# A change to a kernel

A Trainium2 kernel in raw Bass. Each change is traced through the code before it is run; then its result is given, and at the end why.

## The inputs

The reference program's inputs, by name, type and shape:

~~~text
x: float32 [8, 512, 256]
ctx_1024: float32 [8, 512, 256]
L0_attn_Wk: float32 [128, 256]
L0_attn_bk: float32 [128]
L0_attn_Wv: float32 [128, 256]
L0_attn_bv: float32 [128]
L0_attn_Wq: float32 [128, 256]
L0_attn_bq: float32 [128]
L0_attn_Wo: float32 [256, 128]
L0_attn_bo: float32 [256]
L0_xattn_w_q: float32 [256, 256]
L0_xattn_b_q: float32 [256]
L0_xattn_w_k: float32 [256, 256]
L0_xattn_b_k: float32 [256]
L0_xattn_w_v: float32 [256, 256]
L0_xattn_b_v: float32 [256]
L0_xattn_w_o: float32 [256, 256]
L0_xattn_b_o: float32 [256]
L0_ffn_W_qkv: float32 [256, 768]
L0_ffn_b_qkv: float32 [768]
L0_ffn_W_gate: float32 [256, 8]
L0_ffn_b_gate: float32 [8]
L0_ffn_W_experts: float32 [8, 256, 256]
L0_ffn_b_experts: float32 [8, 256]
~~~

## The kernel

This version passes the check below. Parts that the changes do not touch are left out, as marked.

~~~python
from contextlib import ExitStack
import concourse.bass as bass
from concourse import mybir
F32 = mybir.dt.float32
I32 = mybir.dt.int32
F32R = mybir.dt.float32r
ALU = mybir.AluOpType
ACT = mybir.ActivationFunctionType
AX_X = mybir.AxisListType.X
P = 128
B, T, D = 8, 512, 256
DC = D // P
TB = T // P
MEM = 128
H, HD = 16, 16
G, HG = 4, 4
E = 8
TERMS = 3
ROWS = TERMS * HD
VW = HD + 4
SHIFT = 2
SIDES = 2
PAIRS = H // SIDES
HALF = PAIRS // DC
RING = 3
Q_PART = (0, 0, 1)
K_PART = (0, 1, 0)
EPS = 1e-5
DECAY, RATE = 0.99, 0.01
A_AT = [0, 512, 896, 1152]
PHASES = [("C", 0)] + [ph for n in range(B - 1) for ph in (("C", n + 1), ("S", n))] + [("S", B - 1)]
PHASE = {ph: p for p, ph in enumerate(PHASES)}
SLOTS = G * TB
MAX_LEAD = 6
GROUPS = G * len(PHASES)
LIN_FIRST = {"q1": (-23, 0), "k1": (-23, 1), "v1": (-22, 0), "s0": (-22, 1), "s1": (-21, 0), "s23": (-21, 1),
             "o1": (-20, 0), "y01": (-19, 0), "y23": (-19, 1), "kc0": (-18, 0), "cv0": (-18, 0), "x0": (-17, 1),
             "x1": (-16, 0), "qc0": (-15, 0), "cv1": (-15, 1), "kc1": (-14, 0), "qc1": (-14, 1),
             "stats01": (-19, 1), "stats23": (-18, 0), "aggr": (-18, 0), "root": (-18, 0), "apply01": (-18, 0),
             "apply23": (-18, 0),
             "x_bias": (-21, 0), "x1_bias": (-17, 0), "load_xT": (-21, 1), "load_x": (-13, 1), "load_ctx": (-12, 0)}
LIN_SECOND = {"q1": (-13, 0), "k1": (-13, 1), "v1": (-12, 0), "s0": (-6, 1), "s1": (-5, 1), "s23": (-4, 1),
              "o1": (-3, 1), "y01": (-1, 1), "y23": (0, 1), "kc0": (2, 1), "x0": (4, 0), "x1": (5, 0), "qc0": (6, 1),
              "cv0": (5, 1), "cv1": (7, 1), "kc1": (9, 1), "qc1": (10, 1),
              "stats01": (0, 0), "stats23": (1, 0), "aggr": (1, 0), "root": (1, 1), "apply01": (2, 0), "apply23": (2, 1),
              "x_bias": (-4, 0), "x1_bias": (24, 0), "load_xT": (-11, 0), "load_x": (3, 0), "load_ctx": (12, 0)}
LIN_THIRD = {"q1": (-37, 1), "k1": (-36, 1), "v1": (-35, 1), "s0": (-34, 0), "s1": (-33, 0), "s23": (-32, 0),
             "o1": (-31, 0), "y01": (-28, 0), "y23": (-25, 0), "x_bias": (-29, 0)}
LIN = {"q1": (-36, 1), "k1": (-35, 1), "v1": (-34, 1), "s0": (-27, 0), "s1": (-25, 0), "s23": (-24, 0),
       "o1": (-23, 1), "y01": (-21, 0), "y23": (-20, 0), "x0": (-17, 0), "x1": (-16, 0), "kc0": (-14, 1),
       "qc0": (-13, 1), "cv0": (-9, 1), "cv1": (-8, 1), "kc1": (-6, 1), "qc1": (-5, 1),
       "stats01": (-20, 0), "stats23": (-19, 0), "aggr": (-19, 1), "root": (-18, 0), "apply01": (-18, 1),
       "apply23": (-17, 0),
       "x_bias": (-27, 0), "x1_bias": (7, 0), "load_xT": (-33, 0), "load_x": (-17, 1), "load_ctx": (-1, 0)}
MID_LONG = {"hT0": (19, 0), "hT1": (20, 0), "cy0": (21, 1), "cy1": (22, 1), "x2T0": (27, 0), "x2T1": (28, 0),
            "gate": (29, 0), "combT": (32, 0), "be0": (33, 0), "be1": (36, 0), "k3c0": (34, 1), "q3c0": (35, 1),
            "v3a": (38, 1), "v3b": (39, 1), "k3c1": (42, 1), "q3c1": (43, 1),
            "stats01": (22, 1), "stats23": (23, 1), "aggr": (24, 0), "root": (24, 1), "apply01": (25, 1),
            "apply23": (26, 0), "g_exp": (30, 0), "choose": (30, 1)}
MID_SHORT = {"hT0": (18, 0), "hT1": (18, 1), "cy0": (19, 0), "cy1": (19, 1), "x2T0": (21, 0), "x2T1": (21, 1),
             "k3c0": (22, 0), "q3c0": (22, 1), "gate": (24, 0), "k3c1": (27, 1), "q3c1": (28, 1), "v3a": (29, 1),
             "v3b": (31, 1), "combT": (32, 0), "be0": (33, 0), "be1": (36, 0),
             "stats01": (20, 0), "stats23": (20, 0), "aggr": (20, 0), "root": (20, 1), "apply01": (21, 0),
             "apply23": (21, 0), "g_exp": (25, 0), "choose": (25, 0)}
LAST = {"sum": (3, 0), "stats01": (4, 0), "stats23": (4, 1), "aggr": (5, 0), "root": (5, 1), "apply01": (7, 0),
        "apply23": (8, 0), "out": (9, 0)}
MOE_LONG = [(s, 1) for s in (31, 32, 33, 36, 37, 40, 44, 45, 46, 47, 48, 49, 52)] + [(55, 0), (56, 0), (57, 1)]
MOE_FIRST = [(25, 1), (26, 1), (27, 0), (28, 0), (29, 0), (30, 1), (31, 0), (32, 1), (33, 0), (33, 1), (36, 1), (37, 0),
             (39, 0), (40, 0), (41, 0), (41, 1)]
MOE_LAST_BUT_ONE = [(s, 1) for s in (31, 32, 33, 36, 37, 40, 41)] + [(44, 0)] + \
                   [(s, 1) for s in (44, 45, 46, 47, 48, 49)] + [(52, 0), (52, 1)]
MOE_LAST = [(s, 1) for s in (25, 26, 30)] + [(s, 1) for s in range(32, 45)]
MOE_ENTRIES = TB * E // 2 + 2
UNITS_LIN = ("q1", "k1", "v1", "s0", "s1", "s23", "o1", "y01", "y23", "x0", "x1", "kc0", "qc0", "cv0", "cv1", "kc1", "qc1")
UNITS_MID = ("hT0", "hT1", "cy0", "cy1", "x2T0", "x2T1", "k3c0", "q3c0", "gate", "k3c1", "q3c1", "v3a", "v3b",
             "combT", "be0", "be1")
FIRST_HALF, LAST_HALF = 2 * -23, 2 * (SLOTS * len(PHASES) + 10)
def start_of(kind, n):
    return SLOTS * PHASE[kind, n]
def lin_table(n):
    return LIN_FIRST if n == 0 else LIN_SECOND if n == 1 else {**LIN, **LIN_THIRD} if n == 2 else LIN
def lin_at(task, n):
    slot, half = lin_table(n)[task]
    return 2 * (slot + (start_of("C", n) if n >= 2 else 0)) + half
def mid_at(task, n):
    slot, half = (MID_SHORT if n in (0, B - 1) else MID_LONG)[task]
    return 2 * (slot + start_of("C", n)) + half
def last_at(task, n):
    slot, half = LAST[task]
    return 2 * (slot + start_of("S", n) + SLOTS) + half
def moe_at(n, k):
    table = MOE_FIRST if n == 0 else MOE_LAST if n == B - 1 else MOE_LAST_BUT_ONE if n == B - 2 else MOE_LONG
    slot, half = table[k]
    return 2 * (slot + start_of("C", n)) + half
def heads_slot(g):
    return 4 * g + (5 if g in (G * PHASE["C", n] + G - 1 for n in (0, B - 1)) else 6)
# ... lines 97 to 113 left out
UNITS = plan_units()
ORDER = [unit for t in sorted(UNITS) for unit in UNITS[t]]
PLACE = {unit: u for u, unit in enumerate(ORDER)}
SPLITS = ("kc0", "kc1", "qc0", "qc1", "k3c0", "k3c1", "q3c0", "q3c1")
def own_signal(task):
    return task in SPLITS or task in ("be0", "be1", "shift", "heads", "gate") or task.startswith("moe")
TAKEN = {unit: sum(not own_signal(ORDER[v][0]) for v in range(u % 2, u + 1, 2)) for u, unit in enumerate(ORDER)}
ENTRY = {}
# ... lines 122 to 160 left out
OTHERS = plan_others()
FIRST = ("wq1", "wk1", "bq1", "bk1")
EARLY = ("wv1", "bv1", "decay", "wo1", "bo1", "ident")
def head_tile(i):
    g, n = i // (HG * TB), i % (HG * TB)
    return g, n // (TB * SIDES), n // SIDES % TB, n % SIDES
def decoder(nc, x, xT, ctxT, w, out):
    with ExitStack() as ctx:
        def sb(name, shape, dt=F32):
            return ctx.enter_context(nc.sbuf_tensor(name, shape, dt))
        def sem(name):
            return ctx.enter_context(nc.semaphore(name))
        W = {name: sb("w_" + name, list(ap.shape)) for name, ap in w.items() if name != "we"}
# ... lines 174 to 177 left out
        xT_s = sb("xT_s", [P, DC, T])
# ... lines 179 to 183 left out
        v1 = lin[:, 1280:1280 + TB * MEM].rearrange("p (n m) -> p n m", n=TB)
# ... lines 185 to 187 left out
        x1 = sb("x1", [P, TB, D])
# ... lines 189 to 192 left out
        part = {n: sb(n + "_parts", [P, 2, T]) for n in "qk"}
        qs = sb("qs", [P, RING, HALF, T])
        ks = sb("ks", [P, RING, HALF, T])
        v2 = [sb(f"v2_{n}", [P, TB, H * VW + 32 - VW]) for n in range(2)]
        probs = sb("probs", [P, 3, SIDES, T])
        oT = sb("oT", [P, T])
        heads = sb("heads", [P, TB, D])
        maxes = sb("maxes", [P, 2, HG * TB])
        shift_n = sb("shift_n", [P, 2, SIDES, SHIFT, HG // SIDES * TB])
        shift_r = sb("shift_r", [SHIFT * HG * TB, 2, P])
        rsum = sb("rsum", [P, 2, TB, HG])
# ... lines 204 to 222 left out
                    x2[:].rearrange("p k n d -> p (k n d)"))
        sc = ctx.enter_context(nc.psum_tensor("sc", [P, SIDES, 512], F32))
        mx = ctx.enter_context(nc.psum_tensor("mx", [P, 3, 512], F32))
        ms = ctx.enter_context(nc.psum_tensor("ms", [P, 2, 512], F32))
        op = ctx.enter_context(nc.psum_tensor("op", [P, 512], F32))
        w_first, w_in, w_late, we_in = sem("w_first"), sem("w_in"), sem("w_late"), sem("we_in")
        scaled, we_cut, fills = sem("scaled"), sem("we_cut"), sem("fills")
        x_in, xT_in, ctx_in, y_out = sem("x_in"), sem("xT_in"), sem("ctx_in"), sem("y_out")
        stack_in = {"k": sem("stack_k_in"), "q": sem("stack_q_in")}
        shift_in = [sem(f"shift_in{n}") for n in range(2)]
        ms_t = [sem(f"ms_t{n}") for n in range(2)]
        ms_out = [sem(f"ms_out{n}") for n in range(2)]
        max_t, max_out = sem("max_t"), sem("max_out")
        score, exp_out, pv, oT_out = sem("score"), sem("exp_out"), sem("pv"), sem("oT_out")
        part_high = {"k": sem("k_high"), "q": sem("q_high")}
        part_low = {"k": sem("k_low"), "q": sem("q_low")}
        shift_cut, shift_out = sem("shift_cut"), sem("shift_out")
        rs, heads_out = sem("rs"), sem("heads_out")
        res_out = [sem(f"res_out{k}") for k in range(3)]
        ln_step = [sem(f"ln_step{k}") for k in range(3)]
        ln_out = [sem(f"ln_out{k}") for k in range(3)]
        xb_out, x1b_out, x2_low = sem("xb_out"), sem("x1b_out"), sem("x2_low")
        g_step, g_exp = sem("g_step"), sem("g_exp")
        moe_out, acc = sem("moe_out"), sem("acc")
        LN_STEPS = (12, 12, 10)
        G_STEPS = 12
        LATE = tuple(n for n in w if n not in FIRST + EARLY and n != "we")
        block = ctx.enter_context(nc.Block())
        def unit_bank(unit):
            return ms[:, PLACE[unit] % 2, :]
        def wait_unit(eng, *unit):
            eng.wait_ge(ms_t[PLACE[unit] % 2], PLACE[unit] // 2 + 1)
        def wait_unit_out(eng, task, n):
            if task in SPLITS:
                eng.wait_ge(part_low[task[0]], half_stack(task, n) + 1)
            elif task in ("be0", "be1") or task.startswith("moe"):
                eng.wait_ge(moe_out, 2 * ENTRY[task, n] + 2)
            elif task == "shift":
                eng.wait_ge(shift_out, n + 1)
            elif task == "heads":
                eng.wait_ge(heads_out, n + 1)
            elif task == "gate":
                eng.wait_ge(g_step, G_STEPS * n + 1)
            else:
                eng.wait_ge(ms_out[PLACE[task, n] % 2], TAKEN[task, n])
        def half_stack(task, n):
            return 2 * PHASE["S" if "3" in task else "C", n] + int(task[-1])
        def stack_of(g):
            return 2 * (g // G) + g % G // 2
        @block.sync
        def _(sp):
            def load(name, n):
                if name == "load_xT":
                    if n >= 1:
                        wait_unit(sp, "v1", n - 1)
                    sp.dma_start(xT_s[:], xT[n:n + 1].rearrange("o (c p) t -> p (o c) t", p=P)).then_inc(xT_in, 16)
                elif name == "load_x":
                    if n >= 1:
                        sp.wait_ge(ln_out[0], TB * n)
                    sp.dma_start(x_s[:], x[n:n + 1].rearrange("o (n p) d -> p (o n) d", p=P)).then_inc(x_in, 16)
                else:
                    if n >= 1:
                        wait_unit(sp, "kc1", n - 1)
                        wait_unit(sp, "cv1", n - 1)
                    sp.dma_start(ctxT_s[:], ctxT[n:n + 1].rearrange("o (c p) t -> p (o c) t", p=P)).then_inc(ctx_in, 16)
            def stack(name, e):
                dst, which = (ks, K_PART) if name == "k" else (qs, Q_PART)
                sp.wait_ge(part_low[name], e + 1)
                if e == 0:
                    sp.wait_ge(fills, 5)
                if e >= RING:
                    sp.wait_ge(score, 2 * 8 * (e - RING + 1))
                    sp.wait_ge(max_t, 32 * (e - RING + 1))
                for side in range(SIDES):
                    for r in range(TERMS):
                        at = 64 * side + HD * r
                        sp.dma_start(dst[at:at + HD, e % RING, :, :],
                                     part[name][64 * side:64 * side + 64, which[r], :]).then_inc(stack_in[name], 16)
            def shift(g):
                sp.wait_ge(shift_out, g + 1)
                wide = HG // SIDES
                first = wide * (g % 2)
                for side in range(SIDES):
                    at = 64 * side + ROWS
                    rows = SHIFT * wide * TB
                    sp.dma_start(qs[at:at + SHIFT, stack_of(g) % RING, first:first + wide, :]
                                 .rearrange("a h (n t) -> a (h n) t", n=TB),
                                 shift_r[rows * side:rows * side + rows, g % 2, :]).then_inc(shift_in[g % 2], 16)
            def output(n):
                if n + 1 < B:
                    sp.wait_ge(ln_out[2], TB * (n + 1))
                    sp.dma_start(out[n:n + 1].rearrange("o (n p) d -> p (o n) d", p=P), x2[:, n % 2, :, :]).then_inc(y_out, 16)
                else:
                    for h in range(2):
                        sp.wait_ge(ln_out[2], TB * n + 2 * h + 2)
                        sp.dma_start(out[n:n + 1, 2 * h * P:2 * h * P + 2 * P].rearrange("o (n p) d -> p (o n) d", p=P),
                                     x2[:, n % 2, 2 * h:2 * h + 2, :]).then_inc(y_out, 16)
            sp.dma_start(W["wq1"][:], w["wq1"]).then_inc(w_first, 16)
            load("load_xT", 0)
            sp.dma_start(W["wk1"][:], w["wk1"]).then_inc(w_first, 16)
            sp.dma_start(W["decay"][:], w["decay"]).then_inc(w_in, 16)
            load("load_x", 0)
            load("load_ctx", 0)
            for name in LATE:
                sp.dma_start(W[name][:], w[name]).then_inc(w_late, 16)
            for c in range(DC):
                sp.dma_start(we_stage[c], w["we"][:, c, :]).then_inc(we_in, 16)
            for t in range(FIRST_HALF, LAST_HALF + 1):
                for task, n in OTHERS["sp"][t]:
                    if task == "shift":
                        shift(n)
                    elif task in ("stack_k", "stack_q"):
                        stack(task[-1], n)
                    elif task == "out":
                        output(n)
                    else:
                        load(task, n)
            sp.wait_ge(y_out, 16 * (B + 1))
        @block.tensor
        def _(pe):
            def mm(dst, lhsT, rhs, first, last):
                return nc.tensor.matmul(dst, lhsT, rhs, start=first, stop=last, skip_group_check=True)
            def project(dst, wt, src, cols):
                for c in range(DC):
                    last = mm(dst, wt[:, c, cols], src[:, c, :], c == 0, c == DC - 1)
                return last
            def project_rows(bank, width, src, wt, cols, blocks):
                for j, t in enumerate(blocks):
                    for c in range(DC):
                        last = mm(bank[:, j * width:(j + 1) * width], src[:, c, t * P:(t + 1) * P], wt[:, c, cols],
                                  c == 0, c == DC - 1)
                return last
            def transpose_rows(bank, src, c):
                for t in range(TB):
                    last = nc.tensor.transpose(bank[:, t * P:(t + 1) * P], src[:, t, c * P:(c + 1) * P], ident[:])
                return last
            def unit(task, n):
                u = PLACE[task, n]
                bank = ms[:, u % 2, :]
                if u >= 2:
                    wait_unit_out(pe, *ORDER[u - 2])
                if task in ("q1", "k1"):
                    pe.wait_ge(xT_in, 16 * (n + 1))
                    last = project(bank, W["w" + task], xT_s, slice(0, MEM))
                elif task == "v1":
                    pe.wait_ge(xT_in, 16 * (n + 1))
                    last = project_rows(bank, MEM, xT_s, W["wv1"], slice(0, MEM), range(TB))
                elif task in ("s0", "s1", "s23"):
                    wait_unit_out(pe, "q1", n)
                    wait_unit_out(pe, "k1", n)
                    at = 0
                    for i in map(int, task[1:]):
                        last = mm(bank[:, at:at + T - i * P], k1T[:, i * P:i * P + P], q1T[:, i * P:T], True, True)
                        at += T - i * P
                elif task == "o1":
                    wait_unit_out(pe, "v1", n)
                    for name in ("s0", "s1", "s23"):
                        wait_unit_out(pe, name, n)
                    for i in range(TB):
                        last = mm(bank[:, i * P:T], v1[:, i, :], a1[:, A_AT[i]:A_AT[i] + T - i * P], i == 0, i == TB - 1)
                elif task in ("y01", "y23"):
                    wait_unit_out(pe, "o1", n)
                    for j, t in enumerate(map(int, task[1:])):
                        last = mm(bank[:, j * D:j * D + D], o1T[:, t * P:t * P + P], W["wo1"][:], True, True)
                elif task in ("x0", "x1"):
                    pe.wait_ge(ln_out[0], TB * (n + 1))
                    last = transpose_rows(bank, x1, int(task[1]))
                elif task in ("kc0", "kc1"):
                    c = int(task[2])
                    pe.wait_ge(ctx_in, 16 * (n + 1))
                    last = project(bank, W["wk2"], ctxT_s, slice(c * P, c * P + P))
                elif task in ("qc0", "qc1"):
                    c = int(task[2])
                    wait_unit_out(pe, "x0", n)
                    wait_unit_out(pe, "x1", n)
                    last = project(bank, W["wq2"], x1T, slice(c * P, c * P + P))
                elif task in ("cv0", "cv1"):
# ... lines 400 to 445 left out
                else:
                    k = int(task[3:])
                    t, pair = k // (E // 2), k % (E // 2)
                    pe.wait_ge(x2_low, DC * (n + 1))
                    if n == 0:
                        pe.wait_ge(we_cut, 2 * DC)
                    for m, (i, j) in enumerate(((0, 0), (1, 0), (0, 1))):
                        for c in range(DC):
                            last = mm(bank, x2T_part[i][:, c, t * P:t * P + P].bitcast(F32R),
                                      we_part[j][:, c, 2 * pair * D:2 * pair * D + 2 * D].bitcast(F32R),
                                      m == 0 and c == 0, m == 2 and c == DC - 1)
                last.then_inc(ms_t[u % 2], 1)
            def max_tiles(i):
                g, pair, t, _ = head_tile(i)
                e = stack_of(g)
                if i % 32 == 0:
                    for name in "kq":
                        pe.wait_ge(stack_in[name], 16 * TERMS * SIDES * (e + 1))
                if i >= 2:
                    pe.wait_ge(max_out, i - 1)
                for side in range(SIDES):
                    at = 64 * side
                    mm(mx[:, (i + side) % 3, :], qs[at:at + ROWS, e % RING, 2 * (g % 2) + pair, t * P:t * P + P].bitcast(F32R),
                       ks[at:at + ROWS, e % RING, 2 * (g % 2) + pair, :].bitcast(F32R), True, True).then_inc(max_t, 1)
            def scores(s, h):
                g, kb = s // TB, s % TB
                e = stack_of(g)
                if 2 * s + h >= 1:
                    pe.wait_ge(exp_out, 2 * s + h)
                if kb == 0 and h == 0:
                    pe.wait_ge(shift_in[g % 2], 16 * SIDES * (g // 2 + 1))
                for side in range(SIDES):
                    at = 64 * side
                    last = mm(sc[:, side, :],
                              ks[at:at + ROWS + SHIFT, e % RING, 2 * (g % 2) + h, kb * P:kb * P + P].bitcast(F32R),
                              qs[at:at + ROWS + SHIFT, e % RING, 2 * (g % 2) + h, :].bitcast(F32R), True, True)
                last.then_inc(score, 1)
            def values(s):
                g, kb = s // TB, s % TB
                p = g // G
                pe.wait_ge(exp_out, 2 * s + 2)
                if s % SLOTS == 0:
                    layer, n = PHASES[p]
                    for name in ("cv0", "cv1") if layer == "C" else ("v3a", "v3b"):
                        wait_unit_out(pe, name, n)
                if kb == 0 and g >= 1:
                    pe.wait_ge(oT_out, g)
                for j in range(HG):
                    at = (HG * (g % G) + j) * VW
                    last = mm(op[32 * j:32 * j + 32, :], v2[p % 2][:, kb, at:at + 32],
                              probs[:, (2 * s + j // 2) % 3, j % 2, :], kb == 0, kb == TB - 1)
                last.then_inc(pv, 1)
            pe.wait_ge(w_first, 16 * len(FIRST))
            for t in range(FIRST_HALF, LAST_HALF + 1):
                s, h = t // 2, t % 2
                if t == lin_at("v1", 0):
                    pe.wait_ge(w_in, 16 * len(EARLY))
                if t == lin_at("kc0", 0):
                    pe.wait_ge(w_late, 16 * len(LATE))
                    pe.wait_ge(scaled, 4)
                if 0 <= s < SLOTS * len(PHASES):
                    scores(s, h)
                if 0 <= s + MAX_LEAD < SLOTS * len(PHASES):
                    max_tiles(4 * (s + MAX_LEAD) + 2 * h)
                if h == 0 and 1 <= s <= SLOTS * len(PHASES):
                    if s == 1:
                        pe.wait_ge(fills, 5)
                    values(s - 1)
                if h == 1:
                    for task, n in UNITS[t - 1] + UNITS[t]:
                        unit(task, n)
        @block.scalar
        def _(act):
            def copy(dst, src, bias=None):
                if bias is None:
                    return nc.scalar.activation(dst, src, ACT.Copy)
                return nc.scalar.activation(dst, src, ACT.Identity, bias=bias, scale=1.0)
            def high(task, n):
                name, c = task[0], int(task[-1])
                e = half_stack(task, n)
                bias = {"kc": W["bk2"], "qc": bq2, "k3": W["bk3"], "q3": bq3}[task[0:2]]
                if e >= 1:
                    act.wait_ge(stack_in[name], 16 * TERMS * SIDES * e)
                wait_unit(act, task, n)
                copy(part[name][:, 0, :].bitcast(F32R), unit_bank((task, n)), bias[:, c:c + 1]).then_inc(part_high[name], 1)
            def take_out(task, n):
                bank = unit_bank((task, n))
                done = ms_out[PLACE[task, n] % 2]
                if task in ("q1", "k1"):
                    if n >= 1:
                        wait_unit(act, "qc1", n - 1)
                    wait_unit(act, task, n)
                    copy(q1T if task == "q1" else k1T, bank, W["b" + task][:, 0:1]).then_inc(done, 1)
                elif task == "o1":
                    wait_unit(act, task, n)
                    copy(o1T[:], bank).then_inc(done, 1)
                elif task in ("x0", "x1"):
                    wait_unit(act, task, n)
                    copy(x1T[:, int(task[1]), :], bank).then_inc(done, 1)
                elif task in ("hT0", "hT1"):
                    wait_unit(act, task, n)
                    copy(headsT[:, int(task[2]), :], bank).then_inc(done, 1)
                elif task in ("x2T0", "x2T1"):
                    c = int(task[3])
                    wait_unit(act, task, n)
                    copy(x2T[:, c, :], bank)
                    copy(x2T_part[0][:, c, :].bitcast(F32R), bank).then_inc(done, 1)
                elif task == "combT":
                    wait_unit(act, task, n)
                    copy(combT, bank[0:E, :]).then_inc(done, 1)
                elif task in ("be0", "be1"):
                    k = ENTRY[task, n]
                    wait_unit(act, task, n)
                    if k >= 2:
                        act.wait_ge(acc, 2 * (k - 1))
                    copy(moe[:, k % 2, :], bank).then_inc(moe_out, 2)
                elif task.startswith("moe"):
                    k = ENTRY[task, n]
                    t, pair = int(task[3:]) // (E // 2), int(task[3:]) % (E // 2)
                    wait_unit(act, task, n)
                    act.wait_ge(g_step, G_STEPS * (n + 1))
                    if k >= 2:
                        act.wait_ge(acc, 2 * (k - 1))
                    for j in range(2):
                        e = 2 * pair + j
                        nc.scalar.activation(moe[:, k % 2, j * D:j * D + D], bank[:, j * D:j * D + D], ACT.Copy,
                                             scale=comb[:, t, e:e + 1]).then_inc(moe_out, 1)
            def exps(s, h):
                act.wait_ge(score, 2 * s + h + 1)
                if s - 1 + h >= 1:
                    act.wait_ge(pv, s - 1 + h)
                nc.scalar.activation(probs[:, (2 * s + h) % 3, :, :], sc[:], ACT.Exp).then_inc(exp_out, 1)
            def other(task, k, n):
                if task == "oT":
                    act.wait_ge(pv, TB * (k + 1))
                    if k >= 1:
                        wait_unit(act, "heads", k - 1)
                    copy(oT[:], op[:]).then_inc(oT_out, 1)
                elif task in ("apply01", "apply23"):
                    src, dst = ((x_s, x1), (x1b, x2[:, n % 2]))[k]
                    if k == 0 and n >= 1:
                        act.wait_ge(x1b_out, n)
                    if k == 1 and n == 0:
                        act.wait_ge(we_cut, 2 * DC)
                    if k == 1 and n >= 2:
                        act.wait_ge(y_out, 16 * (n - 1))
                    act.wait_ge(ln_step[k], LN_STEPS[k] * (n + 1))
                    for t in (0, 1) if task == "apply01" else (2, 3):
                        nc.scalar.activation(dst[:, t, :], src[:, t, :], ACT.Identity, bias=drop[:, k, t:t + 1],
                                             scale=rstd[:, k, t:t + 1]).then_inc(ln_out[k], 1)
                else:
                    act.wait_ge(g_step, G_STEPS * n + 3)
                    nc.scalar.activation(g_e[:], g_l[:], ACT.Exp).then_inc(g_exp, 1)
# ... lines 599 to 604 left out
            for t in range(FIRST_HALF, LAST_HALF + 1):
                s, h = t // 2, t % 2
                if t == lin_at("y01", 0):
                    act.wait_ge(w_late, 16 * len(LATE))
                    nc.scalar.mul(bq2[:], W["bq2"][:], HD ** -0.5).then_inc(scaled, 1)
                    nc.scalar.mul(bq3[:], W["bq3"][:], HD ** -0.5).then_inc(scaled, 1)
                    nc.scalar.mul(W["wq2"][:], W["wq2"][:], HD ** -0.5).then_inc(scaled, 1)
                    nc.scalar.mul(W["wqkv3"][:, :, 0:D], W["wqkv3"][:, :, 0:D], HD ** -0.5).then_inc(scaled, 1)
                    act.wait_ge(scaled, 4)
                if t == 2 * -12:
                    act.wait_ge(we_in, 16 * DC)
                    for c in range(DC):
                        copy(we_part[0][:, c, :].bitcast(F32R), we_stage[c]).then_inc(we_cut, 1)
                if t == 0:
                    act.wait_ge(we_cut, 2 * DC)
                if 0 <= s < SLOTS * len(PHASES):
                    exps(s, h)
                for task, n in UNITS.get(t - 1, []):
                    if task in SPLITS:
                        high(task, n)
                    else:
                        take_out(task, n)
                for task, k, n in OTHERS["act"][t]:
                    other(task, k, n)
        @block.vector
        def _(dve):
            def low(task, n):
                name, c = task[0], int(task[-1])
                e = half_stack(task, n)
                bias = {"kc": W["bk2"], "qc": bq2, "k3": W["bk3"], "q3": bq3}[task[0:2]]
                dve.wait_ge(part_high[name], e + 1)
                nc.vector.scalar_tensor_tensor(out=part[name][:, 1, :].bitcast(F32R), in0=unit_bank((task, n)),
                                               scalar=bias[:, c:c + 1], in1=part[name][:, 0, :], op0=ALU.add,
                                               op1=ALU.subtract).then_inc(part_low[name], 1)
            def values_in(dst, task, n, h, bias):
                return nc.vector.tensor_tensor(
                    dst[:, 2 * h:2 * h + 2, 0:H * VW].rearrange("p n (h d) -> p n h d", h=H)[:, :, :, 0:HD],
                    unit_bank((task, n)).rearrange("p (n h d) -> p n h d", n=2, h=H),
                    bias[:].rearrange("p (o h d) -> p o h d", o=1, h=H).broadcast_to([P, 2, H, HD]), ALU.add)
            def take_out(task, n):
                bank = unit_bank((task, n))
                done = ms_out[PLACE[task, n] % 2]
                if task in SPLITS:
                    low(task, n)
                elif task == "v1":
                    wait_unit(dve, task, n)
                    nc.vector.tensor_tensor(v1, bank.rearrange("p (n m) -> p n m", n=TB),
                                            W["bv1"][:].rearrange("p (o m) -> p o m", o=1).broadcast_to([P, TB, MEM]),
                                            ALU.add).then_inc(done, 1)
                elif task in ("s0", "s1", "s23"):
                    wait_unit(dve, task, n)
                    at = 0
                    for i in map(int, task[1:]):
                        wide = T - i * P
                        last = nc.vector.tensor_tensor(a1[:, A_AT[i]:A_AT[i] + wide], bank[:, at:at + wide],
                                                       W["decay"][:, 0:wide], ALU.mult)
                        at += wide
                    last.then_inc(done, 1)
                elif task in ("y01", "y23"):
                    h = int(task == "y23")
                    dve.wait_ge(xb_out, n + 1)
                    wait_unit(dve, task, n)
                    nc.vector.tensor_tensor(x_s[:, 2 * h:2 * h + 2, :], bank.rearrange("p (n d) -> p n d", n=2),
                                            x_s[:, 2 * h:2 * h + 2, :], ALU.add).then_inc(done, 1)
                elif task in ("cy0", "cy1"):
                    h = int(task[2])
                    dve.wait_ge(x1b_out, n + 1)
                    wait_unit(dve, task, n)
                    nc.vector.tensor_tensor(x1b[:, 2 * h:2 * h + 2, :], bank.rearrange("p (n d) -> p n d", n=2),
                                            x1b[:, 2 * h:2 * h + 2, :], ALU.add).then_inc(done, 1)
                elif task in ("cv0", "cv1", "v3a", "v3b"):
                    layer, h, bias = ("C", int(task[2]), "bv2") if task[0] == "c" else ("S", int(task == "v3b"), "bv3")
                    p = PHASE[layer, n]
# ... lines 678 to 681 left out
                elif task == "shift":
                    if n >= 2:
                        dve.wait_ge(shift_in[n % 2], 16 * SIDES * (n // 2))
                    wait_unit(dve, task, n)
                    nc.vector.tensor_copy(shift_r[:, n % 2, :], bank[0:SHIFT * HG * TB, 0:P]).then_inc(shift_out, 1)
                elif task == "heads":
                    p, g = n // G, n % G
# ... lines 689 to 691 left out
                    v = bank.rearrange("p (n h d) -> p n h d", n=TB, h=HG)
                    nc.vector.reciprocal(rsum[:, n % 2], v[:, :, :, HD]).then_inc(rs, 1)
                    dve.wait_ge(rs, n + 1)
                    nc.vector.tensor_tensor(heads[:, :, g * HG * HD:(g + 1) * HG * HD].rearrange("p n (h d) -> p n h d", h=HG),
# ... lines 696 to 698 left out
                elif task == "gate":
# ... lines 700 to 704 left out
                    dve.wait_ge(g_step, G_STEPS * n + 1)
                    nc.vector.tensor_reduce(g_m[:], g_p[:], AX_X, ALU.max).then_inc(g_step, 1)
                    dve.wait_ge(g_step, G_STEPS * n + 2)
                    nc.vector.tensor_tensor(g_l[:], g_p[:], g_m[:].rearrange("p (n o) -> p n o", o=1).broadcast_to(wide),
                                            ALU.subtract).then_inc(g_step, 1)
            def max_tile(i):
# ... lines 711 to 713 left out
                dve.wait_ge(max_t, i + 1)
                nc.vector.tensor_reduce(maxes[:, g % 2, at:at + 1], mx[:, i % 3, :], AX_X, ALU.max).then_inc(max_out, 1)
                if i % size == size - 1:
                    m = maxes[:, g % 2, :].rearrange("p (s m) -> p s m", s=SIDES)
# ... lines 718 to 726 left out
            def norm(task, k, n):
                src = (x_s, x1b, x2[:, n % 2])[k]
                step, base = ln_step[k], LN_STEPS[k] * n
                if task in ("stats01", "stats23"):
# ... lines 731 to 737 left out
                    for t in (2 * h, 2 * h + 1):
                        nc.vector.bn_stats(stats[:, k, t, :], src[:, t, :]).then_inc(step, 1)
                else:
                    dve.wait_ge(step, base + TB)
                    for t in range(TB):
                        nc.vector.bn_aggr(mv[:, k, t, :], stats[:, k, t, :]).then_inc(step, 1)
            def last_norm(task, n):
                if task == "sum":
                    dve.wait_ge(acc, 2 * MOE_ENTRIES * (n + 1))
                    dve.wait_ge(heads_out, G * (PHASE["S", n] + 1))
                    for h in range(2):
                        nc.vector.tensor_tensor(x2[:, n % 2, 2 * h:2 * h + 2, :], heads[:, 2 * h:2 * h + 2, :],
                                                x2[:, n % 2, 2 * h:2 * h + 2, :], ALU.add).then_inc(res_out[2], 1)
                else:
                    dve.wait_ge(ln_step[2], LN_STEPS[2] * (n + 1))
                    for t in (0, 1) if task == "apply01" else (2, 3):
                        nc.vector.tensor_scalar(x2[:, n % 2, t, :], x2[:, n % 2, t, :], mv[:, 2, t, 0:1], rstd[:, 2, t:t + 1],
                                                ALU.subtract, ALU.mult).then_inc(ln_out[2], 1)
            def choose(n):
                def g_wait(k):
                    dve.wait_ge(g_step, G_STEPS * n + k)
                wide = [P, TB, E]
                dve.wait_ge(g_exp, n + 1)
                nc.vector.tensor_reduce(g_s[:, 0, :], g_e[:], AX_X, ALU.add).then_inc(g_step, 1)
                g_wait(4)
                nc.vector.reciprocal(g_s[:, 1, :], g_s[:, 0, :]).then_inc(g_step, 1)
                g_wait(5)
                nc.vector.tensor_tensor(g_p[:], g_e[:],
                                        g_s[:, 1, :].rearrange("p (n o) -> p n o", o=1).broadcast_to(wide),
                                        ALU.mult).then_inc(g_step, 1)
                g_wait(6)
                mine = g_p[:].rearrange("p n (e o) -> p n e o", o=1).broadcast_to([P, TB, E, E])
                theirs = g_p[:].rearrange("p n (o e) -> p n o e", o=1).broadcast_to([P, TB, E, E])
                nc.vector.tensor_tensor(above[:], theirs, mine, ALU.is_gt).then_inc(g_step, 1)
                nc.vector.tensor_tensor(tied[:], theirs, mine, ALU.is_equal).then_inc(g_step, 1)
                g_wait(8)
                earlier = W["earlier"][:].rearrange("p (o m) -> p o m", o=1).broadcast_to([P, TB, E * E])
                nc.vector.tensor_tensor(tied[:].rearrange("p n e m -> p n (e m)"),
                                        tied[:].rearrange("p n e m -> p n (e m)"), earlier, ALU.mult) \
                    .then_inc(g_step, 1)
                g_wait(9)
                nc.vector.tensor_tensor(above[:], above[:], tied[:], ALU.add).then_inc(g_step, 1)
                g_wait(10)
                nc.vector.tensor_reduce(rank[:], above[:], AX_X, ALU.add).then_inc(g_step, 1)
                g_wait(11)
                if n >= 1:
                    dve.wait_ge(moe_out, 2 * MOE_ENTRIES * n)
                nc.vector.scalar_tensor_tensor(out=comb[:], in0=rank[:], scalar=2.0, in1=g_p[:],
                                               op0=ALU.is_lt, op1=ALU.mult).then_inc(g_step, 1)
            for side in range(SIDES):
                nc.vector.memset(ks[64 * side + 32:64 * side + 64, :, :, :], 1.0).then_inc(fills, 1)
            dve.wait_ge(w_in, 16 * len(EARLY))
            dve.wait_ge(fills, 5)
            for t in range(FIRST_HALF, LAST_HALF + 1):
                s, h = t // 2, t % 2
                if t == lin_at("kc0", 0) + 1:
                    dve.wait_ge(w_late, 16 * len(LATE))
                if 0 <= s + MAX_LEAD < SLOTS * len(PHASES):
                    for side in range(SIDES):
                        max_tile(4 * (s + MAX_LEAD) + 2 * h + side)
                for task, n in UNITS.get(t - 1, []):
                    take_out(task, n)
                for task, k, n in OTHERS["dve"][t]:
                    if task == "choose":
                        choose(n)
                    elif task in ("sum", "apply01", "apply23"):
                        last_norm(task, n)
                    else:
                        norm(task, k, n)
        @block.gpsimd
        def _(pool):
            def norm(task, k, n):
# ... lines 810 to 816 left out
                elif task == "root":
# ... lines 818 to 822 left out
                    if k < 2:
                        nc.gpsimd.tensor_scalar(less[:, k, :], mv[:, k, :, 0], -1.0, None, ALU.mult).then_inc(step, 1)
                        pool.wait_ge(step, base + 11)
                        nc.gpsimd.tensor_tensor(drop[:, k, :], less[:, k, :], rstd[:, k, :], ALU.mult).then_inc(step, 1)
                else:
                    pool.wait_ge(step, base + LN_STEPS[k])
                    for t in (0, 1) if task == "apply01" else (2, 3):
                        nc.gpsimd.tensor_scalar(x2[:, n % 2, t, :], x2[:, n % 2, t, :], mv[:, 2, t, 0:1], rstd[:, 2, t:t + 1],
                                                ALU.subtract, ALU.mult).then_inc(ln_out[2], 1)
            def other(task, n):
                if task == "x_bias":
                    pool.wait_ge(x_in, 16 * (n + 1))
                    nc.gpsimd.tensor_tensor(x_s[:], x_s[:],
                                            W["bo1"][:].rearrange("p (o d) -> p o d", o=1).broadcast_to([P, TB, D]),
                                            ALU.add).then_inc(xb_out, 1)
                elif task == "x1_bias":
                    pool.wait_ge(ln_out[0], TB * (n + 1))
                    if n >= 1:
                        pool.wait_ge(ln_out[1], TB * n)
                    nc.gpsimd.tensor_tensor(x1b[:], x1[:],
                                            W["bo2"][:].rearrange("p (o d) -> p o d", o=1).broadcast_to([P, TB, D]),
                                            ALU.add).then_inc(x1b_out, 1)
                elif task in ("x2_low0", "x2_low1"):
                    c = int(task[-1])
                    wait_unit_out(pool, f"x2T{c}", n)
                    nc.gpsimd.tensor_tensor(x2T_part[1][:, c, :].bitcast(F32R), x2T[:, c, :], x2T_part[0][:, c, :],
                                            ALU.subtract).then_inc(x2_low, 1)
                elif task in ("be0", "be1"):
                    k, h = ENTRY[task, n], int(task[2])
                    pool.wait_ge(moe_out, 2 * k + 2)
                    if k >= 1:
                        pool.wait_ge(acc, 2 * k)
                    nc.gpsimd.tensor_tensor(x2[:, n % 2, 2 * h:2 * h + 2, :], x2[:, n % 2, 2 * h:2 * h + 2, :],
                                            moe[:, k % 2, :].rearrange("p (n d) -> p n d", n=2), ALU.add).then_inc(acc, 2)
                else:
                    k, t = ENTRY[task, n], int(task[3:]) // (E // 2)
                    for j in range(2):
                        pool.wait_ge(moe_out, 2 * k + j + 1)
                        if k + j >= 1:
                            pool.wait_ge(acc, 2 * k + j)
                        nc.gpsimd.tensor_tensor(x2[:, n % 2, t, :], x2[:, n % 2, t, :], moe[:, k % 2, j * D:j * D + D],
                                                ALU.add).then_inc(acc, 1)
            nc.gpsimd.memset(power[:], -0.5).then_inc(fills, 1)
            for n in range(2):
                nc.gpsimd.memset(v2[n][:], 1.0).then_inc(fills, 1)
            pool.wait_ge(w_in, 16 * len(EARLY))
            pool.wait_ge(fills, 5)
            for t in range(FIRST_HALF, LAST_HALF + 1):
                if t == lin_at("x1_bias", 0):
# ... lines 872 to 882 left out
def by_chunk(a):
    return a.reshape(DC, P, -1).transpose(1, 0, 2)
def head_rows(a):
    return a.reshape(DC, H // DC // SIDES, SIDES, HD, -1).transpose(0, 2, 3, 1, 4).reshape(D, -1)
def kernel(**inputs):
# ... lines 888 to 890 left out
    def arr(name):
        return np.asarray(inputs[name])
    def rows(a):
        return np.broadcast_to(a.reshape(1, -1), (P, a.size))
# ... lines 895 to 920 left out
    ap = {n: nc.dram_tensor(n, a.shape, F32, kind="ExternalInput").ap() for n, a in arrays.items()}
    out = nc.dram_tensor("out_0", x.shape, F32, kind="ExternalOutput").ap()
# ... lines 923 to 926 left out
~~~

## The check

Each version is built for the chip and then run in the instruction-level simulator with its race detector on. The run must end, and the outputs must be finite and agree with the reference within bounds. A version can fail by a data race, a semaphore race, a deadlock, NaN or inf, wrong values, a read of memory that it has not written, or a refusal by the build. The simulator fills memory that was never written with NaN and refuses most reads of bytes that still belong to an earlier tile.

## Change 1, to the kernel above

~~~diff
--- before.py
+++ after.py
@@ -35,11 +35,11 @@
 GROUPS = G * len(PHASES)
 LIN_FIRST = {"q1": (-23, 0), "k1": (-23, 1), "v1": (-22, 0), "s0": (-22, 1), "s1": (-21, 0), "s23": (-21, 1),
              "o1": (-20, 0), "y01": (-19, 0), "y23": (-19, 1), "kc0": (-18, 0), "cv0": (-18, 0), "x0": (-17, 1),
-             "x1": (-16, 0), "qc0": (-15, 0), "cv1": (-15, 1), "kc1": (-14, 0), "qc1": (-14, 1),
+             "x1": (-16, 0), "qc0": (-15, 0), "cv1": (-15, 1), "kc1": (-14, 1), "qc1": (-13, 0),
              "stats01": (-19, 1), "stats23": (-18, 0), "aggr": (-18, 0), "root": (-18, 0), "apply01": (-18, 0),
              "apply23": (-18, 0),
-             "x_bias": (-21, 0), "x1_bias": (-17, 0), "load_xT": (-21, 1), "load_x": (-13, 1), "load_ctx": (-12, 0)}
-LIN_SECOND = {"q1": (-13, 0), "k1": (-13, 1), "v1": (-12, 0), "s0": (-6, 1), "s1": (-5, 1), "s23": (-4, 1),
+             "x_bias": (-21, 0), "x1_bias": (-17, 0), "load_xT": (-21, 1), "load_x": (-12, 0), "load_ctx": (-12, 0)}
+LIN_SECOND = {"q1": (-13, 1), "k1": (-12, 0), "v1": (-14, 0), "s0": (-6, 1), "s1": (-5, 1), "s23": (-4, 1),
               "o1": (-3, 1), "y01": (-1, 1), "y23": (0, 1), "kc0": (2, 1), "x0": (4, 0), "x1": (5, 0), "qc0": (6, 1),
               "cv0": (5, 1), "cv1": (7, 1), "kc1": (9, 1), "qc1": (10, 1),
               "stats01": (0, 0), "stats23": (1, 0), "aggr": (1, 0), "root": (1, 1), "apply01": (2, 0), "apply23": (2, 1),
@@ -241,7 +241,7 @@
         res_out = [sem(f"res_out{k}") for k in range(3)]
         ln_step = [sem(f"ln_step{k}") for k in range(3)]
         ln_out = [sem(f"ln_out{k}") for k in range(3)]
-        xb_out, x1b_out, x2_low = sem("xb_out"), sem("x1b_out"), sem("x2_low")
+        zeros, xb_out, x1b_out, x2_low = sem("zeros"), sem("xb_out"), sem("x1b_out"), sem("x2_low")
         g_step, g_exp = sem("g_step"), sem("g_exp")
         moe_out, acc = sem("moe_out"), sem("acc")
         LN_STEPS = (12, 12, 10)
@@ -274,6 +274,7 @@
             def load(name, n):
                 if name == "load_xT":
                     if n >= 1:
+                        wait_unit(sp, "k1", n - 1)
                         wait_unit(sp, "v1", n - 1)
                     sp.dma_start(xT_s[:], xT[n:n + 1].rearrange("o (c p) t -> p (o c) t", p=P)).then_inc(xT_in, 16)
                 elif name == "load_x":
@@ -293,7 +294,7 @@
                 if e >= RING:
                     sp.wait_ge(score, 2 * 8 * (e - RING + 1))
                     sp.wait_ge(max_t, 32 * (e - RING + 1))
-                for side in range(SIDES):
+                for side in range(SIDES if (name, e) != ("q", 0) else 1):
                     for r in range(TERMS):
                         at = 64 * side + HD * r
                         sp.dma_start(dst[at:at + HD, e % RING, :, :],
@@ -342,6 +343,9 @@
         def _(pe):
             def mm(dst, lhsT, rhs, first, last):
                 return nc.tensor.matmul(dst, lhsT, rhs, start=first, stop=last, skip_group_check=True)
+            def busy(times, wide):
+                for _ in range(times):
+                    mm(op[:, 0:wide], oT[:, 0:P], oT[:, 0:wide], True, True)
             def project(dst, wt, src, cols):
                 for c in range(DC):
                     last = mm(dst, wt[:, c, cols], src[:, c, :], c == 0, c == DC - 1)
@@ -495,9 +499,15 @@
                     last = mm(op[32 * j:32 * j + 32, :], v2[p % 2][:, kb, at:at + 32],
                               probs[:, (2 * s + j // 2) % 3, j % 2, :], kb == 0, kb == TB - 1)
                 last.then_inc(pv, 1)
+            pe.wait_ge(zeros, 1)
+            busy(3, T)
             pe.wait_ge(w_first, 16 * len(FIRST))
             for t in range(FIRST_HALF, LAST_HALF + 1):
                 s, h = t // 2, t % 2
+                if t == lin_at("x0", 0):
+                    busy(3, T)
+                if -MAX_LEAD <= s < 0 and not (h == 1 and UNITS[t - 1] + UNITS[t]):
+                    busy(1, T // 2)
                 if t == lin_at("v1", 0):
                     pe.wait_ge(w_in, 16 * len(EARLY))
                 if t == lin_at("kc0", 0):
@@ -626,6 +636,12 @@
                         take_out(task, n)
                 for task, k, n in OTHERS["act"][t]:
                     other(task, k, n)
+                if t == lin_at("qc0", 0) + 1:
+                    act.wait_ge(fills, 5)
+                    act.wait_ge(part_low["q"], 1)
+                    for i in range(TERMS):
+                        act.dma_start(qs[64 + HD * i:64 + HD * i + HD, 0, :, :],
+                                      part["q"][64:128, Q_PART[i], :]).then_inc(stack_in["q"], 16)
         @block.vector
         def _(dve):
             def low(task, n):
@@ -784,6 +800,7 @@
                     dve.wait_ge(moe_out, 2 * MOE_ENTRIES * n)
                 nc.vector.scalar_tensor_tensor(out=comb[:], in0=rank[:], scalar=2.0, in1=g_p[:],
                                                op0=ALU.is_lt, op1=ALU.mult).then_inc(g_step, 1)
+            nc.vector.memset(oT[:], 0.0).then_inc(zeros, 1)
             for side in range(SIDES):
                 nc.vector.memset(ks[64 * side + 32:64 * side + 64, :, :, :], 1.0).then_inc(fills, 1)
             dve.wait_ge(w_in, 16 * len(EARLY))
~~~

### Trace

1. The diff, hunk by hunk.
- LIN_FIRST: kc1(0) moves from half -28 to -27, qc1(0) from -27 to -26, and load_x from (-13,1) to (-12,0). LIN_SECOND: v1(1) moves to half -28, q1(1) to -25, k1(1) to -24. This alters PLACE, the ms banks, ms_t and TAKEN.
- A new semaphore `zeros`.
- load_xT also waits on unit k1(n-1).
- stack("q", 0) on SP issues side 0 only.
- `busy` on PE: matmuls from oT into op.
- Busy calls before w_first, at x0(0), and in slots -6 to -1.
- ACT issues three DMAs into qs partitions 64 and up at `lin_at("qc0", 0) + 1`, incrementing stack_in["q"].
- DVE memsets oT and increments `zeros`.

2. Unit order. PE runs `UNITS[t - 1] + UNITS[t]` at odd t. At t=-29: qc0(0) from -30, then cv1(0) from -29. At t=-27: v1(1) from -28, then kc1(0). At t=-25: qc1(0) from -26, then q1(1). At t=-23: k1(1) from -24. plan_units is left out, so this takes each key as its lin_at value. Numbering cv1 as c gives v1(1)=c+1, kc1(0)=c+2, qc1(0)=c+3, q1(1)=c+4, k1(1)=c+5. Banks alternate.

3. Can a bank be overwritten before it is taken out? Each unit with u >= 2 calls `wait_unit_out(pe, *ORDER[u - 2])`. v1(1) waits for qc0(0): part_low["q"] >= 1. kc1(0) waits for cv1(0) through ms_out. qc1(0) waits for v1(1) through ms_out and TAKEN. q1(1) waits for kc1(0): part_low["k"] >= 2. k1(1) waits for qc1(0): part_low["q"] >= 2. TAKEN is recomputed from the same ORDER, counting only units that increment ms_out on that parity. ACT and DVE share ms_out, but two increments of one bank are separated by this chain, so no wait can be met by the wrong one.

4. Input xT_s. Batch 1 now reads it in the order v1, q1, k1; batches 0 and 2 onward read it q1, k1, v1. Is the reload covered in both orders? load_xT(2) waits on k1(1) and v1(1), and k1(1) is last. TensorE completes matmuls in program order, so k1 covers q1. load_xT(1) waits on k1(0) and v1(0). v1(1) itself waits `xT_in >= 32`, issued in SP's stream at half -41 after v1(0). No later unit is needed, so there is no cycle.

5. Tile v1, written by DVE after v1(1). Its last reader is o1(0) at half -40, earlier on PE than v1(1), and DVE waits on ms_t of v1(1). Formerly v1(1) followed qc1(0), so its take-out was also behind the reads of x1T. Now it precedes qc1(0), which reads x1T at t=-25. Does `lin[:, 1280:1792]` overlap x1T? The definitions of x1T, q1T and k1T are left out. The wait on qc1(n-1) stands in the q1/k1 take-out, which indicates that x1T shares bytes with q1T/k1T; x1T's 1024 columns equal those two tiles together. a1 (1280 columns) is written while s1 and s23 still read q1T and k1T, so these are outside a1, and v1 has its own range. The printed lines show no overlap; this remains the unseen point.

6. q1T(1). ACT takes q1(1) at t=-24 and waits on unit qc1(0), which PE issued just before q1(1). qc1(0)'s high part is taken on ACT at t=-25. That order is consistent.

7. The split stack. SP's loop becomes `range(1)` for ("q", 0): three DMAs to partitions 0, 16, 32. ACT writes 64, 80, 96 from `part["q"][64:128, Q_PART[i], :]`, with the same source, shapes and ring slot 0 as the removed side 1. The total is 3*16 + 3*16 = 96. max_tiles waits 16*3*2*(0+1) = 96. All six are needed.

8. Are ACT's DMA sources ready? At t=-29 ACT runs `high("qc0", 0)`, since UNITS[-30] holds qc0, then reaches the added block. It waits part_low["q"] >= 1; DVE's low waited part_high["q"] >= 1, so both halves have landed. Does DVE need anything ACT does later? DVE at t=-29 reaches low from earlier work only. fills reaches 5 from two DVE memsets and three Pool memsets, none needing ACT. No cycle appears.

9. Can e=1 increments fill the count for e=0? SP's stack("q", 1) waits part_low["q"] >= 2, which needs high(qc1), which waits stack_in["q"] >= 96. So all six e=0 transfers have landed before any of e=1 is issued. The same wait protects part["q"] from overwriting. The Trainium skill's DMA page says only the full increment means landed, and every wait here is on a full multiple. ACT is an HWDGE issuer, and these are plain fp32 copies. A DMA semaphore fed from two queues is not used at partial counts.

10. SP progress. load_x(1) at half -24 waits ln_out[0] >= 4, and load_ctx(1) waits kc1(0) and cv1(0). kc1(0) needs cv1's take-out; high(kc1), at t=-26, waits stack_in["k"] >= 96 from stack_k 0, tied to kc0. plan_others, which places the stacks, is left out. q1(1) and k1(1) need only earlier stacks.

11. busy operands. lhsT oT[:, 0:128], rhs oT[:, 0:512] or 0:256, fp32, output op[128, 512] = 2 KiB, one bank. oT is [P, 512], zeroed in full by DVE before `zeros` reaches 1, which PE awaits before the first call. Results are 0*0, finite. Nothing awaits PE before `zeros`, so there is no hang. The subscript UNITS[t - 1] is evaluated only at h == 1, where the old code also reads it.

12. op and oT later. The last busy is at s=-1; values begin at s=1, on the same in-order PE, with start at kb=0 in each of the four quadrants. The PSUM page says `first_mm` clears the bank on the written quadrants, so the zeros and their bits do not leak. ACT's first read of op and first write of oT wait pv >= 4, behind every busy and hence behind the memset. No other engine touches op earlier in the printed lines, and PSUM stays at 2+3+2+1 = 8 banks.

13. Remaining: load_x one half later still waits on ln_out[0]. The busy at t=-33 precedes x0's unit and adds no wait. DVE's new memset is followed by independent ks memsets.

14. Weighing. No failure was found. The riskiest new access is ACT's DMA of partitions 64 to 127 of part["q"] into qs; `act.wait_ge(part_low["q"], 1)` closes its source and `stack_in["q"] >= 96` in high(qc1) and in max_tiles closes its end. A leftover doubt is an unseen overlap of v1 with x1T, which would be a data race. The forecast is a pass.

Verdict before the run: it passes the check (chance of passing: 85 in 100).

### Result

The version passed the check. It also gave the right result on a Trainium2 chip.

## Why change 1 passed

A near version failed with a data race:

~~~text
RaceCondition: Single-core race (core 0)
WRITE(xT_s) without proper synchronization with prior op READ(xT_s) which is PE instruction #65, but this WRITE is only synchronized with PE instructions through #62. The current op is SDMA packets on HWDGE queue of SP (qSPDynamicHW) engines 0,1,2,3,4,5,6,7,8,9,10,11,12,13,14,15 (#48 on engine 0).
Prior Instruction I-1016 :  PE Matmult wait:S[xT_in]>=32 out=[dt.float32@ms_set+512:[[1024, 128], [1, 512]]] in=[dt.float32@xT_s_set:[[1024, 128], [1, 512]], dt.float32@w_wk1_set:[[256, 128], [1, 128]]] start_tensor_calc=True stop_tensor_calc=False tile_size=(128, 128) tile_position=(0, 0) 
[cut]
~~~

From that version to this one:

~~~diff
--- before.py
+++ after.py
@@ -275,4 +275,5 @@
                 if name == "load_xT":
                     if n >= 1:
+                        wait_unit(sp, "k1", n - 1)
                         wait_unit(sp, "v1", n - 1)
                     sp.dma_start(xT_s[:], xT[n:n + 1].rearrange("o (c p) t -> p (o c) t", p=P)).then_inc(xT_in, 16)
~~~

The easiest thing to break was the reload of `xT_s` for batch 2. `LIN_SECOND` now gives `"v1": (-14, 0)`, `"q1": (-13, 1)`, `"k1": (-12, 0)`, halves -28, -25 and -24. Batch 1 therefore reads `xT_s` in the order v1, q1, k1. Before, v1 was last, so `wait_unit(sp, "v1", n - 1)` alone covered all three readers. Now it says nothing about q1 and k1. The added `wait_unit(sp, "k1", n - 1)` covers them: k1 is batch 1's last reader, and by the Trainium skill's TensorE page matmuls complete in program order. The kept v1 wait serves the other batches, where v1 is still last.

The near version lacks only that line. Its message names a WRITE of `xT_s` by SP's queue against PE instruction #65, a matmul with `w_wk1_set` and `S[xT_in]>=32`: that is k1 of batch 1, so the write is `load_xT` for n = 2. SP was ordered with PE only through #62. Other waits of SP likely brought it that far, past v1.

The rule comes from the code and the message: the reload must wait for the last reader of the old contents.

The trace in hindsight. The forecast was right. Step 4 decided it: it set out both read orders, found k1(1) last, and gave the line that orders the reload; the near version's race confirms it. Step 14 ranked ACT's transfers into `qs` as the riskiest access, while the near version shows the `xT_s` reload broke when its line was missing. Steps 2, 5 and 10 rested on left-out lines (`plan_units`, the tile definitions, `plan_others`). The pass settles, for the simulator, step 5's doubt about v1 and x1T sharing bytes and step 10's doubt about the place of the stacks. The chip run gave the right result, but does not by itself prove that no race exists.

To carry over. When a schedule table reorders units that read one reloaded buffer, find the last reader for each batch under its own table, and check that the load waits for that reader and not only for the one that used to be last.
